# A change to a kernel

A Trainium2 kernel in Tile for eight cores. Each change is traced through the code before it is run; then its result is given, and at the end why.

## The inputs

From the reference program:

~~~python
kernel_name = 'mk_seq_preln_d1_jaxref_r8_e61fa3'
~~~

The reference program's inputs, by name, type and shape, before any split over the cores:

~~~text
L0_attn_chunk: bfloat16 [16, 512, 128]
L0_attn_Wq: bfloat16 [128, 128]
L0_attn_bq: bfloat16 [128]
L0_attn_Wk: bfloat16 [128, 128]
L0_attn_bk: bfloat16 [128]
L0_attn_Wv: bfloat16 [128, 128]
L0_attn_bv: bfloat16 [128]
L0_attn_Wo: bfloat16 [128, 128]
L0_attn_bo: bfloat16 [128]
L0_ffn_gate_w: bfloat16 [8, 128]
L0_ffn_gate_b: bfloat16 [8]
L0_ffn_w1: bfloat16 [8, 256, 128]
L0_ffn_b1: bfloat16 [8, 256]
L0_ffn_w3: bfloat16 [8, 256, 128]
L0_ffn_b3: bfloat16 [8, 256]
L0_ffn_w2: bfloat16 [8, 128, 128]
L0_ffn_b2: bfloat16 [8, 128]
L0_ffn_sw1: bfloat16 [256, 128]
L0_ffn_sb1: bfloat16 [256]
L0_ffn_sw3: bfloat16 [256, 128]
L0_ffn_sb3: bfloat16 [256]
L0_ffn_sw2: bfloat16 [128, 128]
L0_ffn_sb2: bfloat16 [128]
~~~

## The kernel

This version passes the check below.

~~~python
import concourse.bass as bass
from concourse import mybir
from concourse.dve_ops import TENSOR_MUL_SAT
BF = mybir.dt.bfloat16
F32 = mybir.dt.float32
A = mybir.AluOpType
F = mybir.ActivationFunctionType
AX = mybir.AxisListType
ALL = ("core_a", "core_b", "hbm")
ALPHA = 1.702
LIMIT = 7.0
def input_shard_spec():
    s = {"L0_attn_chunk": (ALL, None, None)}
    for n in ("w1", "w3", "w2"):
        s["L0_ffn_" + n] = (ALL, None, None)
    for n in ("b1", "b3"):
        s["L0_ffn_" + n] = (ALL, None)
    return s
def kernel(tc, ins, outs):
    nc = tc.nc
    out = outs[0]
    a = {k[len("L0_attn_"):]: v for k, v in ins.items() if k.startswith("L0_attn_")}
    f = {k[len("L0_ffn_"):]: v for k, v in ins.items() if k.startswith("L0_ffn_")}
    x = a["chunk"]
    NB = 2
    with tc.tile_pool(name="const", bufs=1) as cp, \
         tc.tile_pool(name="work", bufs=2) as wp, \
         tc.tile_pool(name="moe", bufs=4) as mp, \
         tc.tile_pool(name="psb", bufs=3, space=bass.MemoryType.PSUM) as pb, \
         tc.tile_pool(name="pss", bufs=2, space=bass.MemoryType.PSUM) as pss:
        def col(t):
            return t[:].unsqueeze(1)
        xs = []
        for b in range(NB):
            t = cp.tile([128, 4, 128], BF, name=f"x{b}")
            xs.append(t)
        nc.sync.dma_start(out=xs[0][:], in_=x[0].rearrange("(p c) d -> p c d", c=4))
        wa = cp.tile([128, 4, 128], BF, name="wa")
        ba = cp.tile([128, 3], BF, name="ba")
        nc.scalar.dma_start(out=wa[:, 3], in_=a["Wo"][:, :])
        nc.scalar.dma_start(out=wa[:, 2], in_=a["Wv"][:, :])
        nc.sync.dma_start(out=wa[:, 0], in_=a["Wq"][:, :])
        nc.sync.dma_start(out=wa[:, 1], in_=a["Wk"][:, :])
        nc.scalar.dma_start(out=ba[:, 2:3], in_=col(a["bv"]))
        nc.sync.dma_start(out=ba[:, 0:1], in_=col(a["bq"]))
        nc.sync.dma_start(out=ba[:, 1:2], in_=col(a["bk"]))
        nc.sync.dma_start(out=xs[1][:], in_=x[1].rearrange("(p c) d -> p c d", c=4))
        bob = cp.tile([128, 128], BF, name="bob")
        nc.gpsimd.dma_start(out=bob[:], in_=a["bo"][:].partition_broadcast(128))
        we = cp.tile([128, 2, 5, 128], BF, name="we")
        be = cp.tile([128, 2, 4], BF, name="be")
        nc.scalar.dma_start(out=we[:, 0, 0:2], in_=f["w1"][0].rearrange("(p t) d -> p t d", t=2))
        nc.sync.dma_start(out=we[:, 0, 2:4], in_=f["w3"][0].rearrange("(p t) d -> p t d", t=2))
        nc.scalar.dma_start(out=we[:, 0, 4], in_=f["w2"][0])
        nc.sync.dma_start(out=be[:, 0, 0:2], in_=f["b1"][0].rearrange("(p t) -> p t", t=2))
        nc.sync.dma_start(out=be[:, 0, 2:4], in_=f["b3"][0].rearrange("(p t) -> p t", t=2))
        nc.gpsimd.dma_start(out=we[:, 1, 0:2], in_=f["sw1"][:, :].rearrange("(p t) d -> p t d", t=2))
        nc.gpsimd.dma_start(out=we[:, 1, 2:4], in_=f["sw3"][:, :].rearrange("(p t) d -> p t d", t=2))
        nc.gpsimd.dma_start(out=we[:, 1, 4], in_=f["sw2"][:, :])
        nc.gpsimd.dma_start(out=be[:, 1, 0:2], in_=f["sb1"][:].rearrange("(p t) -> p t", t=2))
        nc.gpsimd.dma_start(out=be[:, 1, 2:4], in_=f["sb3"][:].rearrange("(p t) -> p t", t=2))
        gw = cp.tile([8, 128], BF, name="gw")
        nc.scalar.dma_start(out=gw[:], in_=f["gate_w"][:, :])
        gb = cp.tile([128, 8], BF, name="gb")
        nc.gpsimd.dma_start(out=gb[:], in_=f["gate_b"][:].partition_broadcast(128))
        b2 = cp.tile([9, 128], BF, name="b2")
        nc.sync.dma_start(out=b2[0:8, :], in_=f["b2"][:, :])
        nc.sync.dma_start(out=b2[8:9, :], in_=f["sb2"][:].unsqueeze(0))
        ident = cp.tile([128, 128], BF, name="ident")
        nc.gpsimd.memset(ident[:], 1.0)
        nc.gpsimd.affine_select(out=ident[:], in_=ident[:], compare_op=A.is_equal, fill=0.0, base=0,
                                pattern=[[-1, 128]], channel_multiplier=1)
        mask = cp.tile([128, 128], BF, name="mask")
        nc.gpsimd.memset(mask[:], 1.0)
        nc.gpsimd.affine_select(out=mask[:], in_=mask[:], compare_op=A.is_ge, fill=0.0, base=0,
                                pattern=[[1, 128]], channel_multiplier=-1)
        eps = cp.tile([128, 1], F32, name="eps")
        nc.vector.memset(eps[:], 1e-5)
        def transpose_to(dst, srcs, scale=None, eng="act"):
            n = len(srcs)
            pt = pss.tile([128, n, 128], BF, name="pt", tag="s")
            for i, s in enumerate(srcs):
                k = s.shape[0]
                nc.tensor.transpose(pt[:, i, 0:k], s, ident[0:k, 0:k])
            k = srcs[0].shape[0]
            if eng == "act":
                if scale is None:
                    nc.scalar.copy(dst, pt[:, :, 0:k])
                else:
                    nc.scalar.mul(dst, pt[:, :, 0:k], scale)
            else:
                nc.vector.tensor_copy(dst, pt[:, :, 0:k])
        def augment(dst, src, bias, n, eng):
            eng.tensor_tensor(dst[:, 0:n, 0:127], src[:, 0:n, 0:127],
                              src[:, 0:n, 127:128].to_broadcast([128, n, 127]), A.subtract)
            eng.tensor_copy(dst[:, 0:n, 127], bias)
        wqk = cp.tile([128, 2, 128], BF, name="wqk")
        augment(wqk, wa, ba[:, 0:2], 2, nc.vector)
        wqkT = cp.tile([128, 2, 128], BF, name="wqkT")
        transpose_to(wqkT[:], [wqk[:, 0], wqk[:, 1]], eng="dve")
        woT = cp.tile([128, 1, 128], BF, name="woT")
        transpose_to(woT[:], [wa[:, 3]])
        pvo = pss.tile([128, 129], F32, name="pvo", tag="s")
        nc.tensor.matmul(pvo[:, 0:128], woT[:, 0], wa[:, 2], start=True, stop=True, skip_group_check=True)
        nc.tensor.matmul(pvo[:, 128:129], woT[:, 0], ba[:, 2:3], start=True, stop=True, skip_group_check=True)
        vo = cp.tile([128, 1, 128], BF, name="vo")
        vcol = cp.tile([128, 2], F32, name="vcol")
        nc.vector.tensor_copy(vcol[:], pvo[:, 127:129])
        nc.vector.tensor_scalar(vo[:, 0, 0:127], pvo[:, 0:127], vcol[:, 0:1], None, A.subtract)
        nc.vector.tensor_copy(vo[:, 0, 127:128], vcol[:, 1:2])
        wvoT = cp.tile([128, 1, 128], BF, name="wvoT")
        transpose_to(wvoT[:], [vo[:, 0]])
        gwa = cp.tile([8, 1, 128], BF, name="gwa")
        nc.gpsimd.tensor_tensor(gwa[:, 0, 0:127], gw[:, 0:127], gw[:, 127:128].to_broadcast([8, 127]), A.subtract)
        nc.gpsimd.memset(gwa[:, 0, 127:128], 0.0)
        gwT = cp.tile([128, 1, 8], BF, name="gwT")
        transpose_to(gwT[:], [gwa[:, 0]], eng="dve")
        wx = cp.tile([128, 2, 4, 128], BF, name="wx")
        wT = cp.tile([128, 2, 5, 128], BF, name="wT")
        wall = cp.tile([128, 8, 640], BF, name="wall")
        for i in (0, 1):
            augment(wx[:, i], we[:, i], be[:, i], 4, nc.gpsimd)
            transpose_to(wT[:, i, 0:4], [wx[:, i, k] for k in range(4)])
            transpose_to(wT[:, i, 4:5], [we[:, i, 4]], scale=1.0 / ALPHA)
        mine = wT[:, 0].rearrange("p k f -> p (k f)")
        with tc.collective(replica_groups=[list(range(8))], shared_outs=[wall[:]], sems=1) as cc:
            (recv,) = cc.sems
            inc = cc.remote_dma_broadcast_einops(wall[:], mine, remote_sem=recv, repeat="R p f -> S p R f")
            cc.wait_inc(recv, inc, acquire=[wall[:]])
        def wexp(e, k):
            if e == 8:
                return wT[:, 1, k]
            return wall[:, e, 128 * k:128 * k + 128]
        def layernorm(dst, src, b, n):
            st = wp.tile([128, 4, 6], F32, name="st")
            mv = wp.tile([128, 4, 2], F32, name="mv")
            for c in range(4):
                nc.vector.bn_stats(st[:, c], src[:, c])
            for c in range(4):
                nc.vector.bn_aggr(mv[:, c], st[:, c])
            rs = wp.tile([128, 4], F32, name="rs")
            nc.scalar.activation(rs[:], mv[:, :, 1], F.Ln, bias=eps[:])
            nc.scalar.activation(rs[:], rs[:], F.Exp, scale=-0.5)
            for c in range(4):
                nc.vector.tensor_scalar(dst[:, c, 0:127], src[:, c, 0:127], mv[:, c, 0:1], rs[:, c:c + 1],
                                        A.subtract, A.mult)
        asb, vps, xn1, xn2 = [], [], [], []
        for b in range(NB):
            t = cp.tile([128, 4, 512], BF, name=f"asb{b}")
            for j in range(1, 4):
                nc.gpsimd.memset(t[:, j, 0:128 * j], 0.0)
            asb.append(t)
            t = cp.tile([128, 4, 129], BF, name=f"vp{b}")
            nc.gpsimd.memset(t[:, :, 128:129], 1.0)
            vps.append(t)
            t = cp.tile([128, 4, 128], BF, name=f"xn1{b}")
            nc.gpsimd.memset(t[:, :, 127:128], 1.0)
            xn1.append(t)
            t = cp.tile([128, 4, 128], BF, name=f"xn2{b}")
            nc.gpsimd.memset(t[:, :, 127:128], 1.0)
            xn2.append(t)
        x1s, xT2s, cwbs, cwTs = [], [], [], []
        for b in range(NB):
            xb = wp.tile([128, 4, 128], F32, name="xb")
            nc.gpsimd.tensor_tensor(xb[:], xs[b][:], bob[:].unsqueeze(1).to_broadcast([128, 4, 128]), A.add)
            layernorm(xn1[b], xs[b], b, 1)
            pt = pss.tile([128, 4, 128], BF, name="pt1", tag="s")
            for c in range(4):
                nc.tensor.transpose(pt[:, c], xn1[b][:, c], ident[:])
            xT = wp.tile([128, 512], BF, name="xT")
            nc.scalar.copy(xT[:].rearrange("d (p c) -> d c p", c=4), pt[:])
            z = pb.tile([128, 2, 512], F32, name="z", tag="b")
            for i in range(2):
                nc.tensor.matmul(z[:, i], wqkT[:, i], xT[:], start=True, stop=True)
            pv = pss.tile([128, 4, 128], F32, name="pv", tag="s")
            for j in range(4):
                nc.tensor.matmul(pv[:, j], xT[:, 128 * j:128 * j + 128], wvoT[:, 0], start=True, stop=True,
                                 skip_group_check=True)
            ez = wp.tile([128, 2, 512], BF, name="ez")
            nc.scalar.activation(ez[:], z[:], F.Exp)
            nc.vector.tensor_scalar(ez[:], ez[:], 1.0, None, A.min)
            qk = wp.tile([128, 2, 512], BF, name="qk")
            nc.vector.scalar_tensor_tensor(qk[:], z[:], 1.0, ez[:], A.add, A.max)
            nc.scalar.copy(vps[b][:, :, 0:128], pv[:])
            for h in range(2):
                pa = pb.tile([128, 1024], F32, name="pa", tag="b")
                for jj in range(2):
                    j = 2 * h + jj
                    nc.tensor.matmul(pa[:, 512 * jj + 128 * j:512 * jj + 512], qk[:, 1, 128 * j:128 * j + 128],
                                     qk[:, 0, 128 * j:512], start=True, stop=True)
                for jj in range(2):
                    j = 2 * h + jj
                    nc.vector.tensor_tensor(asb[b][:, j, 128 * j:128 * j + 128],
                                            pa[:, 512 * jj + 128 * j:512 * jj + 128 * j + 128], mask[:], A.mult)
                    if j < 3:
                        nc.scalar.copy(asb[b][:, j, 128 * j + 128:512], pa[:, 512 * jj + 128 * j + 128:512 * jj + 512])
            po = pb.tile([128, 4, 256], F32, name="po", tag="b")
            av = asb[b][:].rearrange("s j (p c) -> s j c p", c=4)
            for c in range(4):
                for j in range(4):
                    nc.tensor.matmul(po[:, c, 0:129], av[:, j, c], vps[b][:, j], start=(j == 0), stop=(j == 3),
                                     skip_group_check=True)
            rd = wp.tile([128, 4], F32, name="rd")
            nc.vector.tensor_scalar(rd[:], po[:, :, 128], 1e-6, None, A.add)
            nc.vector.reciprocal(rd[:], rd[:])
            x1 = cp.tile([128, 4, 128], F32, name=f"x1{b}")
            for c in range(4):
                nc.vector.scalar_tensor_tensor(x1[:, c], po[:, c, 0:128], rd[:, c:c + 1], xb[:, c], A.mult, A.add)
            x1s.append(x1)
            layernorm(xn2[b], x1, b, 2)
            pt = pss.tile([128, 4, 128], BF, name="pt2", tag="s")
            for c in range(4):
                nc.tensor.transpose(pt[:, c], xn2[b][:, c], ident[:])
            xT2 = cp.tile([128, 512], BF, name=f"xT2{b}")
            nc.scalar.copy(xT2[:].rearrange("d (c p) -> d c p", c=4), pt[:])
            xT2s.append(xT2)
            pg = pss.tile([128, 4, 8], F32, name="pg", tag="s")
            for c in range(4):
                nc.tensor.matmul(pg[:, c], xT2[:, 128 * c:128 * c + 128], gwT[:, 0], start=True, stop=True,
                                 skip_group_check=True)
            mx = wp.tile([128, 4], F32, name="mx")
            nc.vector.tensor_reduce(mx[:], pg[:], AX.X, A.max)
            sc = wp.tile([128, 4, 8], F32, name="sc")
            nc.vector.tensor_tensor(sc[:], pg[:], mx[:].unsqueeze(2).to_broadcast([128, 4, 8]), A.subtract)
            nc.scalar.activation(sc[:], sc[:], F.Exp)
            sm = wp.tile([128, 4], F32, name="sm")
            nc.vector.tensor_reduce(sm[:], sc[:], AX.X, A.add)
            nc.vector.reciprocal(sm[:], sm[:])
            nc.vector.tensor_tensor(sc[:], sc[:], sm[:].unsqueeze(2).to_broadcast([128, 4, 8]), A.mult)
            bi = wp.tile([128, 4, 8], F32, name="bi")
            nc.vector.tensor_tensor(bi[:], sc[:], gb[:].unsqueeze(1).to_broadcast([128, 4, 8]), A.add)
            m8 = wp.tile([128, 4, 8], F32, name="m8")
            for c in range(4):
                nc.vector.max(m8[:, c], bi[:, c])
            nc.vector.tensor_tensor(bi[:], bi[:], m8[:, :, 1:2].to_broadcast([128, 4, 8]), A.is_ge)
            cw = wp.tile([128, 4, 9], BF, name="cw")
            nc.vector.memset(cw[:, :, 8:9], 1.0)
            nc.vector.tensor_tensor(cw[:, :, 0:8], bi[:], sc[:], A.mult)
            pc = pss.tile([128, 4, 128], BF, name="pc", tag="s")
            for c in range(4):
                nc.tensor.transpose(pc[0:9, c], cw[:, c], ident[:])
            cwT = cp.tile([9, 512], BF, name=f"cwT{b}")
            nc.vector.tensor_copy(cwT[:].rearrange("e (c p) -> e c p", c=4), pc[0:9])
            cwTs.append(cwT)
            cwd = nc.dram_tensor(f"cwd{b}", [8, 512], BF)
            nc.sync.dma_start(out=cwd[:, :], in_=cwT[0:8, :])
            cwb = cp.tile([128, 8, 512], BF, name=f"cwb{b}")
            nc.sync.dma_start(out=cwb[:].rearrange("p e t -> p (e t)"),
                              in_=cwd[:, :].flatten().partition_broadcast(128))
            cwbs.append(cwb)
        for b in range(NB):
            y = pss.tile([128, 4, 128], F32, name=f"y{b}", tag="s")
            for i, e in enumerate([8, 0, 1, 2, 3, 4, 5, 6, 7]):
                h1 = pb.tile([128, 2, 512], F32, name="h1", tag="b")
                h3 = pb.tile([128, 2, 512], F32, name="h3", tag="b")
                for k in range(2):
                    nc.tensor.matmul(h1[:, k], wexp(e, k), xT2s[b][:], start=True, stop=True)
                for k in range(2):
                    nc.tensor.matmul(h3[:, k], wexp(e, 2 + k), xT2s[b][:], start=True, stop=True)
                t1 = mp.tile([128, 2, 512], BF, name="t1")
                nc.scalar.copy(t1[:], h1[:])
                gl = mp.tile([128, 2, 512], BF, name="gl")
                nc.vector.custom_op(TENSOR_MUL_SAT, out=gl[:, 0], in0=h3[:, 0], in1=t1[:, 0], s0=LIMIT, s1=-3.0e38)
                nc.vector.custom_op(TENSOR_MUL_SAT, out=gl[:, 1], in0=h3[:, 1], in1=t1[:, 1], s0=LIMIT, s1=-LIMIT)
                s = mp.tile([128, 512], BF, name="s")
                nc.scalar.activation(s[:], gl[:, 0], F.Silu, scale=ALPHA)
                if e < 8:
                    sd = mp.tile([128, 512], BF, name="sd")
                    nc.gpsimd.tensor_tensor(sd[:], s[:], cwbs[b][:, e], A.mult)
                else:
                    sd = s
                nc.vector.tensor_scalar(gl[:, 1], gl[:, 1], 1.0, None, A.add)
                at = mp.tile([128, 512], BF, name="at")
                nc.vector.tensor_tensor(at[:], sd[:], gl[:, 1], A.mult)
                for c in range(4):
                    nc.tensor.matmul(y[:, c], at[:, 128 * c:128 * c + 128], wexp(e, 4),
                                     start=(i == 0 and c == 0), stop=False, skip_group_check=True)
            for c in range(4):
                nc.tensor.matmul(y[:, c], cwTs[b][:, 128 * c:128 * c + 128], b2[:], start=False, stop=True,
                                 skip_group_check=True)
            yo = cp.tile([128, 512], BF, name=f"yo{b}")
            nc.vector.tensor_tensor(yo[:].rearrange("p (c d) -> p c d", c=4), y[:], x1s[b][:], A.add)
            every = cp.tile([128, 8, 512], BF, name=f"every{b}")
            with tc.collective(replica_groups=[list(range(8))], shared_outs=[every[:]], sems=1) as cc:
                (recv,) = cc.sems
                inc = cc.remote_dma_broadcast_einops(every[:], yo[:], remote_sem=recv, repeat="R p f -> S p R f")
                cc.wait_inc(recv, inc, acquire=[every[:]])
            ov = out[:, :, :].rearrange("(r b) (p c) d -> b p r (c d)", b=2, c=4)
            nc.sync.dma_start(out=ov[b], in_=every[:])
~~~

## The check

Each version is built for the chip and then run in the instruction-level simulator with its race detector on. The run must end, and the outputs must be finite and agree with the reference within bounds. A version can fail by a data race, a semaphore race, a deadlock, NaN or inf, wrong values, a read of memory that it has not written, or a refusal by the build. The simulator fills memory that was never written with NaN and refuses most reads of bytes that still belong to an earlier tile. Tile gives a tile its slot at its first write; tiles of one tag take their slots in the order in which the code first writes them, while other ready work may be reordered; a deadlock over slots is found when the kernel is built.

## Change 1, to the kernel above

~~~diff
--- before.py
+++ after.py
@@ -24,58 +24,77 @@
     x = a["chunk"]
     NB = 2
     with tc.tile_pool(name="const", bufs=1) as cp, \
-         tc.tile_pool(name="work", bufs=2) as wp, \
-         tc.tile_pool(name="moe", bufs=4) as mp, \
+         tc.tile_pool(name="moe", bufs=5) as mp, \
          tc.tile_pool(name="psb", bufs=3, space=bass.MemoryType.PSUM) as pb, \
          tc.tile_pool(name="pss", bufs=2, space=bass.MemoryType.PSUM) as pss:
         def col(t):
             return t[:].unsqueeze(1)
-        xs = []
-        for b in range(NB):
-            t = cp.tile([128, 4, 128], BF, name=f"x{b}")
-            xs.append(t)
-        nc.sync.dma_start(out=xs[0][:], in_=x[0].rearrange("(p c) d -> p c d", c=4))
-        wa = cp.tile([128, 4, 128], BF, name="wa")
-        ba = cp.tile([128, 3], BF, name="ba")
-        nc.scalar.dma_start(out=wa[:, 3], in_=a["Wo"][:, :])
-        nc.scalar.dma_start(out=wa[:, 2], in_=a["Wv"][:, :])
-        nc.sync.dma_start(out=wa[:, 0], in_=a["Wq"][:, :])
-        nc.sync.dma_start(out=wa[:, 1], in_=a["Wk"][:, :])
-        nc.scalar.dma_start(out=ba[:, 2:3], in_=col(a["bv"]))
-        nc.sync.dma_start(out=ba[:, 0:1], in_=col(a["bq"]))
-        nc.sync.dma_start(out=ba[:, 1:2], in_=col(a["bk"]))
-        nc.sync.dma_start(out=xs[1][:], in_=x[1].rearrange("(p c) d -> p c d", c=4))
-        bob = cp.tile([128, 128], BF, name="bob")
-        nc.gpsimd.dma_start(out=bob[:], in_=a["bo"][:].partition_broadcast(128))
-        we = cp.tile([128, 2, 5, 128], BF, name="we")
-        be = cp.tile([128, 2, 4], BF, name="be")
-        nc.scalar.dma_start(out=we[:, 0, 0:2], in_=f["w1"][0].rearrange("(p t) d -> p t d", t=2))
-        nc.sync.dma_start(out=we[:, 0, 2:4], in_=f["w3"][0].rearrange("(p t) d -> p t d", t=2))
-        nc.scalar.dma_start(out=we[:, 0, 4], in_=f["w2"][0])
-        nc.sync.dma_start(out=be[:, 0, 0:2], in_=f["b1"][0].rearrange("(p t) -> p t", t=2))
-        nc.sync.dma_start(out=be[:, 0, 2:4], in_=f["b3"][0].rearrange("(p t) -> p t", t=2))
-        nc.gpsimd.dma_start(out=we[:, 1, 0:2], in_=f["sw1"][:, :].rearrange("(p t) d -> p t d", t=2))
-        nc.gpsimd.dma_start(out=we[:, 1, 2:4], in_=f["sw3"][:, :].rearrange("(p t) d -> p t d", t=2))
-        nc.gpsimd.dma_start(out=we[:, 1, 4], in_=f["sw2"][:, :])
-        nc.gpsimd.dma_start(out=be[:, 1, 0:2], in_=f["sb1"][:].rearrange("(p t) -> p t", t=2))
-        nc.gpsimd.dma_start(out=be[:, 1, 2:4], in_=f["sb3"][:].rearrange("(p t) -> p t", t=2))
-        gw = cp.tile([8, 128], BF, name="gw")
-        nc.scalar.dma_start(out=gw[:], in_=f["gate_w"][:, :])
-        gb = cp.tile([128, 8], BF, name="gb")
-        nc.gpsimd.dma_start(out=gb[:], in_=f["gate_b"][:].partition_broadcast(128))
-        b2 = cp.tile([9, 128], BF, name="b2")
-        nc.sync.dma_start(out=b2[0:8, :], in_=f["b2"][:, :])
-        nc.sync.dma_start(out=b2[8:9, :], in_=f["sb2"][:].unsqueeze(0))
         ident = cp.tile([128, 128], BF, name="ident")
         nc.gpsimd.memset(ident[:], 1.0)
         nc.gpsimd.affine_select(out=ident[:], in_=ident[:], compare_op=A.is_equal, fill=0.0, base=0,
                                 pattern=[[-1, 128]], channel_multiplier=1)
-        mask = cp.tile([128, 128], BF, name="mask")
+        ones = cp.tile([2, 512], BF, name="ones")
+        nc.vector.memset(ones[:], 1.0)
+        neg1 = cp.tile([128, 1], F32, name="neg1")
+        nc.vector.memset(neg1[:], -1.0)
+        warm = cp.tile([128, 1], F32, name="warm")
+        nc.scalar.activation(warm[:], neg1[:], F.Exp)
+        brow = cp.tile([2, 2, 128], BF, name="brow")
+        nc.vector.memset(brow[:], 1.0)
+        xs = [cp.tile([128, 4, 128], BF, name=f"x{b}") for b in range(NB)]
+        wa = cp.tile([128, 4, 128], BF, name="wa")
+        bvc = cp.tile([128, 1], BF, name="bvc")
+        bob = cp.tile([128, 128], BF, name="bob")
+        we = cp.tile([128, 2, 5, 128], BF, name="we")
+        be = cp.tile([128, 2, 4], BF, name="be")
+        gw = cp.tile([8, 128], BF, name="gw")
+        gb = cp.tile([128, 8], BF, name="gb")
+        b2 = cp.tile([9, 128], BF, name="b2")
+        nc.sync.dma_start(out=xs[0][:], in_=x[0].rearrange("(p c) d -> p c d", c=4))
+        nc.scalar.dma_start(out=wa[:, 1], in_=a["Wk"][:, :])
+        nc.sync.dma_start(out=wa[:, 0], in_=a["Wq"][:, :])
+        nc.sync.dma_start(out=brow[0:1, 0], in_=a["bq"][:].unsqueeze(0))
+        nc.sync.dma_start(out=brow[0:1, 1], in_=a["bk"][:].unsqueeze(0))
+        nc.gpsimd.dma_start(out=wa[:, 3], in_=a["Wo"][:, :])
+        nc.gpsimd.dma_start(out=wa[:, 2], in_=a["Wv"][:, :])
+        nc.sync.dma_start(out=xs[1][:], in_=x[1].rearrange("(p c) d -> p c d", c=4))
+        nc.gpsimd.dma_start(out=bvc[:], in_=col(a["bv"]))
+        nc.gpsimd.dma_start(out=bob[:], in_=a["bo"][:].partition_broadcast(128))
+        nc.sync.dma_start(out=we[:, 0, 0:2], in_=f["w1"][0].rearrange("(p t) d -> p t d", t=2))
+        nc.sync.dma_start(out=we[:, 0, 2:4], in_=f["w3"][0].rearrange("(p t) d -> p t d", t=2))
+        nc.sync.dma_start(out=we[:, 0, 4], in_=f["w2"][0])
+        nc.sync.dma_start(out=be[:, 0, 0:2], in_=f["b1"][0].rearrange("(p t) -> p t", t=2))
+        nc.sync.dma_start(out=be[:, 0, 2:4], in_=f["b3"][0].rearrange("(p t) -> p t", t=2))
+        nc.sync.dma_start(out=we[:, 1, 0:2], in_=f["sw1"][:, :].rearrange("(p t) d -> p t d", t=2))
+        nc.sync.dma_start(out=we[:, 1, 2:4], in_=f["sw3"][:, :].rearrange("(p t) d -> p t d", t=2))
+        nc.sync.dma_start(out=we[:, 1, 4], in_=f["sw2"][:, :])
+        nc.sync.dma_start(out=be[:, 1, 0:2], in_=f["sb1"][:].rearrange("(p t) -> p t", t=2))
+        nc.sync.dma_start(out=be[:, 1, 2:4], in_=f["sb3"][:].rearrange("(p t) -> p t", t=2))
+        nc.sync.dma_start(out=gw[:], in_=f["gate_w"][:, :])
+        nc.sync.dma_start(out=gb[:], in_=f["gate_b"][:].partition_broadcast(128))
+        nc.sync.dma_start(out=b2[0:8, :], in_=f["b2"][:, :])
+        nc.sync.dma_start(out=b2[8:9, :], in_=f["sb2"][:].unsqueeze(0))
+        mask = cp.tile([128, 4, 128], BF, name="mask")
         nc.gpsimd.memset(mask[:], 1.0)
         nc.gpsimd.affine_select(out=mask[:], in_=mask[:], compare_op=A.is_ge, fill=0.0, base=0,
-                                pattern=[[1, 128]], channel_multiplier=-1)
-        eps = cp.tile([128, 1], F32, name="eps")
-        nc.vector.memset(eps[:], 1e-5)
+                                pattern=[[0, 4], [1, 128]], channel_multiplier=-1)
+        asb, vps, xn2 = [], [], []
+        for b in range(NB):
+            t = cp.tile([128, 4, 512], BF, name=f"asb{b}")
+            for j in range(1, 4):
+                nc.gpsimd.memset(t[:, j, 0:128 * j], 0.0)
+            asb.append(t)
+            t = cp.tile([128, 4, 129], BF, name=f"vp{b}")
+            nc.gpsimd.memset(t[:, :, 128:129], 1.0)
+            vps.append(t)
+            t = cp.tile([128, 4, 128], BF, name=f"xn2{b}")
+            nc.gpsimd.memset(t[:, :, 127:128], 1.0)
+            xn2.append(t)
+        cws = []
+        for b in range(NB):
+            t = cp.tile([128, 4, 9], BF, name=f"cw{b}")
+            nc.gpsimd.memset(t[:, :, 8:9], 1.0)
+            cws.append(t)
         def transpose_to(dst, srcs, scale=None, eng="act"):
             n = len(srcs)
             pt = pss.tile([128, n, 128], BF, name="pt", tag="s")
@@ -90,200 +109,239 @@
                     nc.scalar.mul(dst, pt[:, :, 0:k], scale)
             else:
                 nc.vector.tensor_copy(dst, pt[:, :, 0:k])
-        def augment(dst, src, bias, n, eng):
-            eng.tensor_tensor(dst[:, 0:n, 0:127], src[:, 0:n, 0:127],
-                              src[:, 0:n, 127:128].to_broadcast([128, n, 127]), A.subtract)
-            eng.tensor_copy(dst[:, 0:n, 127], bias)
-        wqk = cp.tile([128, 2, 128], BF, name="wqk")
-        augment(wqk, wa, ba[:, 0:2], 2, nc.vector)
         wqkT = cp.tile([128, 2, 128], BF, name="wqkT")
-        transpose_to(wqkT[:], [wqk[:, 0], wqk[:, 1]], eng="dve")
         woT = cp.tile([128, 1, 128], BF, name="woT")
-        transpose_to(woT[:], [wa[:, 3]])
-        pvo = pss.tile([128, 129], F32, name="pvo", tag="s")
-        nc.tensor.matmul(pvo[:, 0:128], woT[:, 0], wa[:, 2], start=True, stop=True, skip_group_check=True)
-        nc.tensor.matmul(pvo[:, 128:129], woT[:, 0], ba[:, 2:3], start=True, stop=True, skip_group_check=True)
-        vo = cp.tile([128, 1, 128], BF, name="vo")
-        vcol = cp.tile([128, 2], F32, name="vcol")
-        nc.vector.tensor_copy(vcol[:], pvo[:, 127:129])
-        nc.vector.tensor_scalar(vo[:, 0, 0:127], pvo[:, 0:127], vcol[:, 0:1], None, A.subtract)
-        nc.vector.tensor_copy(vo[:, 0, 127:128], vcol[:, 1:2])
-        wvoT = cp.tile([128, 1, 128], BF, name="wvoT")
-        transpose_to(wvoT[:], [vo[:, 0]])
-        gwa = cp.tile([8, 1, 128], BF, name="gwa")
-        nc.gpsimd.tensor_tensor(gwa[:, 0, 0:127], gw[:, 0:127], gw[:, 127:128].to_broadcast([8, 127]), A.subtract)
-        nc.gpsimd.memset(gwa[:, 0, 127:128], 0.0)
+        wvoT = cp.tile([128, 128], BF, name="wvoT")
+        bvo = cp.tile([1, 128], BF, name="bvo")
         gwT = cp.tile([128, 1, 8], BF, name="gwT")
-        transpose_to(gwT[:], [gwa[:, 0]], eng="dve")
         wx = cp.tile([128, 2, 4, 128], BF, name="wx")
         wT = cp.tile([128, 2, 5, 128], BF, name="wT")
         wall = cp.tile([128, 8, 640], BF, name="wall")
-        for i in (0, 1):
-            augment(wx[:, i], we[:, i], be[:, i], 4, nc.gpsimd)
+        def attn_prep():
+            transpose_to(wqkT[:], [wa[:, 0], wa[:, 1]])
+            transpose_to(woT[:], [wa[:, 3]])
+            pvo = pss.tile([128, 2, 128], F32, name="pvo", tag="s")
+            nc.tensor.matmul(pvo[:, 0], wa[:, 2], woT[:, 0], start=True, stop=True, skip_group_check=True)
+            nc.tensor.matmul(pvo[0:1, 1], bvc[:], woT[:, 0], start=True, stop=True, skip_group_check=True)
+            nc.scalar.copy(wvoT[:], pvo[:, 0])
+            nc.scalar.copy(bvo[:], pvo[0:1, 1])
+        def expert_prep(i):
+            nc.gpsimd.tensor_tensor(wx[:, i, :, 0:127], we[:, i, 0:4, 0:127],
+                                    we[:, i, 0:4, 127:128].to_broadcast([128, 4, 127]), A.subtract)
+            nc.gpsimd.tensor_copy(wx[:, i, :, 127], be[:, i])
+            yield
             transpose_to(wT[:, i, 0:4], [wx[:, i, k] for k in range(4)])
             transpose_to(wT[:, i, 4:5], [we[:, i, 4]], scale=1.0 / ALPHA)
-        mine = wT[:, 0].rearrange("p k f -> p (k f)")
-        with tc.collective(replica_groups=[list(range(8))], shared_outs=[wall[:]], sems=1) as cc:
-            (recv,) = cc.sems
-            inc = cc.remote_dma_broadcast_einops(wall[:], mine, remote_sem=recv, repeat="R p f -> S p R f")
-            cc.wait_inc(recv, inc, acquire=[wall[:]])
+            if i == 0:
+                mine = wT[:, 0].rearrange("p k f -> p (k f)")
+                with tc.collective(replica_groups=[list(range(8))], shared_outs=[wall[:]], sems=1) as cc:
+                    (recv,) = cc.sems
+                    inc = cc.remote_dma_broadcast_einops(wall[:], mine, remote_sem=recv, repeat="R p f -> S p R f")
+                    cc.wait_inc(recv, inc, acquire=[wall[:]])
+            yield
+        def gate_prep():
+            gwa = cp.tile([8, 1, 128], BF, name="gwa")
+            nc.gpsimd.tensor_tensor(gwa[:, 0, 0:127], gw[:, 0:127], gw[:, 127:128].to_broadcast([8, 127]), A.subtract)
+            nc.gpsimd.memset(gwa[:, 0, 127:128], 0.0)
+            transpose_to(gwT[:], [gwa[:, 0]])
         def wexp(e, k):
             if e == 8:
                 return wT[:, 1, k]
             return wall[:, e, 128 * k:128 * k + 128]
-        def layernorm(dst, src, b, n):
-            st = wp.tile([128, 4, 6], F32, name="st")
-            mv = wp.tile([128, 4, 2], F32, name="mv")
+        def layernorm(dst, src, tag, width, pool):
+            st = cp.tile([128, 4, 6], F32, name="st" + tag)
+            mv = cp.tile([128, 4, 2], F32, name="mv" + tag)
             for c in range(4):
                 nc.vector.bn_stats(st[:, c], src[:, c])
             for c in range(4):
                 nc.vector.bn_aggr(mv[:, c], st[:, c])
-            rs = wp.tile([128, 4], F32, name="rs")
-            nc.scalar.activation(rs[:], mv[:, :, 1], F.Ln, bias=eps[:])
-            nc.scalar.activation(rs[:], rs[:], F.Exp, scale=-0.5)
-            for c in range(4):
-                nc.vector.tensor_scalar(dst[:, c, 0:127], src[:, c, 0:127], mv[:, c, 0:1], rs[:, c:c + 1],
-                                        A.subtract, A.mult)
-        asb, vps, xn1, xn2 = [], [], [], []
-        for b in range(NB):
-            t = cp.tile([128, 4, 512], BF, name=f"asb{b}")
-            for j in range(1, 4):
-                nc.gpsimd.memset(t[:, j, 0:128 * j], 0.0)
-            asb.append(t)
-            t = cp.tile([128, 4, 129], BF, name=f"vp{b}")
-            nc.gpsimd.memset(t[:, :, 128:129], 1.0)
-            vps.append(t)
-            t = cp.tile([128, 4, 128], BF, name=f"xn1{b}")
-            nc.gpsimd.memset(t[:, :, 127:128], 1.0)
-            xn1.append(t)
-            t = cp.tile([128, 4, 128], BF, name=f"xn2{b}")
-            nc.gpsimd.memset(t[:, :, 127:128], 1.0)
-            xn2.append(t)
-        x1s, xT2s, cwbs, cwTs = [], [], [], []
-        for b in range(NB):
-            xb = wp.tile([128, 4, 128], F32, name="xb")
+            rs = cp.tile([128, 4], F32, name="rs" + tag)
+            nc.gpsimd.tensor_scalar(rs[:], mv[:, :, 1], 1e-5, -0.5, A.add, A.pow)
+            if pool:
+                tmp = cp.tile([128, 4, 128], F32, name="lt" + tag)
+                nc.gpsimd.tensor_tensor(tmp[:], src[:], mv[:, :, 0:1].to_broadcast([128, 4, 128]), A.subtract)
+                nc.gpsimd.tensor_tensor(dst[:, :, 0:width], tmp[:, :, 0:width],
+                                        rs[:].unsqueeze(2).to_broadcast([128, 4, width]), A.mult)
+            else:
+                for c in range(4):
+                    nc.vector.tensor_scalar(dst[:, c, 0:width], src[:, c, 0:width], mv[:, c, 0:1], rs[:, c:c + 1],
+                                            A.subtract, A.mult)
+        x1s, xT2s, cwbs, cwTs = [None] * 2, [None] * 2, [None] * 2, [None] * 2
+        last_exp = []
+        def attention(b):
+            xn1 = cp.tile([128, 4, 128], BF, name=f"xn1{b}")
+            layernorm(xn1, xs[b], f"a{b}", 128, b == 1)
+            yield
+            xb = cp.tile([128, 4, 128], F32, name=f"xb{b}")
             nc.gpsimd.tensor_tensor(xb[:], xs[b][:], bob[:].unsqueeze(1).to_broadcast([128, 4, 128]), A.add)
-            layernorm(xn1[b], xs[b], b, 1)
             pt = pss.tile([128, 4, 128], BF, name="pt1", tag="s")
             for c in range(4):
-                nc.tensor.transpose(pt[:, c], xn1[b][:, c], ident[:])
-            xT = wp.tile([128, 512], BF, name="xT")
+                nc.tensor.transpose(pt[:, c], xn1[:, c], ident[:])
+            xT = cp.tile([128, 512], BF, name=f"xT{b}")
             nc.scalar.copy(xT[:].rearrange("d (p c) -> d c p", c=4), pt[:])
+            yield
             z = pb.tile([128, 2, 512], F32, name="z", tag="b")
             for i in range(2):
-                nc.tensor.matmul(z[:, i], wqkT[:, i], xT[:], start=True, stop=True)
+                nc.tensor.matmul(z[:, i], brow[:, i], ones[:], start=True, stop=False)
+                nc.tensor.matmul(z[:, i], wqkT[:, i], xT[:], start=False, stop=True)
+            ez = cp.tile([128, 2, 512], BF, name=f"ez{b}")
+            nc.scalar.activation(ez[:], z[:], F.Exp, bias=neg1[:])
+            qk = cp.tile([128, 2, 512], BF, name=f"qk{b}")
+            nc.vector.scalar_tensor_tensor(qk[:], z[:], 1.0, ez[:], A.max, A.min)
+            yield
             pv = pss.tile([128, 4, 128], F32, name="pv", tag="s")
             for j in range(4):
-                nc.tensor.matmul(pv[:, j], xT[:, 128 * j:128 * j + 128], wvoT[:, 0], start=True, stop=True,
+                nc.tensor.matmul(pv[:, j], ones[0:1, 0:128], bvo[:], start=True, stop=False, skip_group_check=True)
+                nc.tensor.matmul(pv[:, j], xT[:, 128 * j:128 * j + 128], wvoT[:], start=False, stop=True,
                                  skip_group_check=True)
-            ez = wp.tile([128, 2, 512], BF, name="ez")
-            nc.scalar.activation(ez[:], z[:], F.Exp)
-            nc.vector.tensor_scalar(ez[:], ez[:], 1.0, None, A.min)
-            qk = wp.tile([128, 2, 512], BF, name="qk")
-            nc.vector.scalar_tensor_tensor(qk[:], z[:], 1.0, ez[:], A.add, A.max)
             nc.scalar.copy(vps[b][:, :, 0:128], pv[:])
-            for h in range(2):
-                pa = pb.tile([128, 1024], F32, name="pa", tag="b")
-                for jj in range(2):
-                    j = 2 * h + jj
-                    nc.tensor.matmul(pa[:, 512 * jj + 128 * j:512 * jj + 512], qk[:, 1, 128 * j:128 * j + 128],
-                                     qk[:, 0, 128 * j:512], start=True, stop=True)
-                for jj in range(2):
-                    j = 2 * h + jj
-                    nc.vector.tensor_tensor(asb[b][:, j, 128 * j:128 * j + 128],
-                                            pa[:, 512 * jj + 128 * j:512 * jj + 128 * j + 128], mask[:], A.mult)
-                    if j < 3:
-                        nc.scalar.copy(asb[b][:, j, 128 * j + 128:512], pa[:, 512 * jj + 128 * j + 128:512 * jj + 512])
+            yield
+            pd = pss.tile([128, 4, 128], F32, name="pd", tag="s")
+            for j in range(4):
+                nc.tensor.matmul(pd[:, j], qk[:, 1, 128 * j:128 * j + 128], qk[:, 0, 128 * j:128 * j + 128],
+                                 start=True, stop=True, skip_group_check=True)
+            po2 = pb.tile([128, 2, 512], F32, name="po2", tag="b")
+            offs = [po2[:, 0, 0:384], po2[:, 1, 0:256], po2[:, 1, 256:384]]
+            for j in range(3):
+                nc.tensor.matmul(offs[j], qk[:, 1, 128 * j:128 * j + 128], qk[:, 0, 128 * j + 128:512],
+                                 start=True, stop=True, skip_group_check=True)
+            diag = asb[b][:].rearrange("s j t -> s (j t)")
+            diag = bass.AP(diag.tensor, diag.offset, [list(diag.ap[0]), [640, 4], [1, 128]])
+            nc.vector.tensor_tensor(diag, pd[:], mask[:], A.mult)
+            for j in range(3):
+                nc.scalar.copy(asb[b][:, j, 128 * j + 128:512], offs[j])
+            yield
             po = pb.tile([128, 4, 256], F32, name="po", tag="b")
             av = asb[b][:].rearrange("s j (p c) -> s j c p", c=4)
             for c in range(4):
                 for j in range(4):
                     nc.tensor.matmul(po[:, c, 0:129], av[:, j, c], vps[b][:, j], start=(j == 0), stop=(j == 3),
                                      skip_group_check=True)
-            rd = wp.tile([128, 4], F32, name="rd")
+            rd = cp.tile([128, 4], F32, name=f"rd{b}")
             nc.vector.tensor_scalar(rd[:], po[:, :, 128], 1e-6, None, A.add)
             nc.vector.reciprocal(rd[:], rd[:])
             x1 = cp.tile([128, 4, 128], F32, name=f"x1{b}")
             for c in range(4):
                 nc.vector.scalar_tensor_tensor(x1[:, c], po[:, c, 0:128], rd[:, c:c + 1], xb[:, c], A.mult, A.add)
-            x1s.append(x1)
-            layernorm(xn2[b], x1, b, 2)
+            x1s[b] = x1
+            yield
+            layernorm(xn2[b], x1, f"b{b}", 127, b == 1)
             pt = pss.tile([128, 4, 128], BF, name="pt2", tag="s")
             for c in range(4):
                 nc.tensor.transpose(pt[:, c], xn2[b][:, c], ident[:])
             xT2 = cp.tile([128, 512], BF, name=f"xT2{b}")
             nc.scalar.copy(xT2[:].rearrange("d (c p) -> d c p", c=4), pt[:])
-            xT2s.append(xT2)
+            xT2s[b] = xT2
+            yield
             pg = pss.tile([128, 4, 8], F32, name="pg", tag="s")
             for c in range(4):
                 nc.tensor.matmul(pg[:, c], xT2[:, 128 * c:128 * c + 128], gwT[:, 0], start=True, stop=True,
                                  skip_group_check=True)
-            mx = wp.tile([128, 4], F32, name="mx")
+            mx = cp.tile([128, 4], F32, name=f"mx{b}")
             nc.vector.tensor_reduce(mx[:], pg[:], AX.X, A.max)
-            sc = wp.tile([128, 4, 8], F32, name="sc")
+            sc = cp.tile([128, 4, 8], F32, name=f"sc{b}")
             nc.vector.tensor_tensor(sc[:], pg[:], mx[:].unsqueeze(2).to_broadcast([128, 4, 8]), A.subtract)
-            nc.scalar.activation(sc[:], sc[:], F.Exp)
-            sm = wp.tile([128, 4], F32, name="sm")
+            last_exp.append(nc.scalar.activation(sc[:], sc[:], F.Exp))
+            sm = cp.tile([128, 4], F32, name=f"sm{b}")
             nc.vector.tensor_reduce(sm[:], sc[:], AX.X, A.add)
             nc.vector.reciprocal(sm[:], sm[:])
             nc.vector.tensor_tensor(sc[:], sc[:], sm[:].unsqueeze(2).to_broadcast([128, 4, 8]), A.mult)
-            bi = wp.tile([128, 4, 8], F32, name="bi")
+            bi = cp.tile([128, 4, 8], F32, name=f"bi{b}")
             nc.vector.tensor_tensor(bi[:], sc[:], gb[:].unsqueeze(1).to_broadcast([128, 4, 8]), A.add)
-            m8 = wp.tile([128, 4, 8], F32, name="m8")
+            m8 = cp.tile([128, 4, 8], F32, name=f"m8{b}")
             for c in range(4):
                 nc.vector.max(m8[:, c], bi[:, c])
             nc.vector.tensor_tensor(bi[:], bi[:], m8[:, :, 1:2].to_broadcast([128, 4, 8]), A.is_ge)
-            cw = wp.tile([128, 4, 9], BF, name="cw")
-            nc.vector.memset(cw[:, :, 8:9], 1.0)
+            cw = cws[b]
             nc.vector.tensor_tensor(cw[:, :, 0:8], bi[:], sc[:], A.mult)
+            yield
             pc = pss.tile([128, 4, 128], BF, name="pc", tag="s")
             for c in range(4):
                 nc.tensor.transpose(pc[0:9, c], cw[:, c], ident[:])
             cwT = cp.tile([9, 512], BF, name=f"cwT{b}")
-            nc.vector.tensor_copy(cwT[:].rearrange("e (c p) -> e c p", c=4), pc[0:9])
-            cwTs.append(cwT)
+            nc.scalar.copy(cwT[:].rearrange("e (c p) -> e c p", c=4), pc[0:9])
+            cwTs[b] = cwT
             cwd = nc.dram_tensor(f"cwd{b}", [8, 512], BF)
             nc.sync.dma_start(out=cwd[:, :], in_=cwT[0:8, :])
             cwb = cp.tile([128, 8, 512], BF, name=f"cwb{b}")
             nc.sync.dma_start(out=cwb[:].rearrange("p e t -> p (e t)"),
                               in_=cwd[:, :].flatten().partition_broadcast(128))
-            cwbs.append(cwb)
-        for b in range(NB):
-            y = pss.tile([128, 4, 128], F32, name=f"y{b}", tag="s")
-            for i, e in enumerate([8, 0, 1, 2, 3, 4, 5, 6, 7]):
-                h1 = pb.tile([128, 2, 512], F32, name="h1", tag="b")
-                h3 = pb.tile([128, 2, 512], F32, name="h3", tag="b")
+            cwbs[b] = cwb
+            yield
+        def step(g, n=1):
+            for _ in range(n):
+                next(g, None)
+        a0, a1 = attention(0), attention(1)
+        p0, p1 = expert_prep(0), expert_prep(1)
+        step(a0)
+        attn_prep()
+        step(a0, 2)
+        step(a1, 1)
+        step(p0, 1)
+        step(a0, 2)
+        step(p0, 1)
+        step(a1, 2)
+        step(a0, 1)
+        step(p1, 2)
+        gate_prep()
+        step(a1, 2)
+        step(a0, 1)
+        step(a1, 1)
+        step(a0, 1)
+        step(a0, 20)
+        step(a1, 20)
+        def unit(b, y, q, experts, first):
+            n = 512 // len(experts)
+            lo = 256 * q
+            h1 = pb.tile([128, 2, 512], F32, name="h1", tag="b")
+            h3 = pb.tile([128, 2, 512], F32, name="h3", tag="b")
+            rhs = xT2s[b][:, lo:lo + n]
+            for w0, h in ((0, h1), (2, h3)):
                 for k in range(2):
-                    nc.tensor.matmul(h1[:, k], wexp(e, k), xT2s[b][:], start=True, stop=True)
-                for k in range(2):
-                    nc.tensor.matmul(h3[:, k], wexp(e, 2 + k), xT2s[b][:], start=True, stop=True)
-                t1 = mp.tile([128, 2, 512], BF, name="t1")
-                nc.scalar.copy(t1[:], h1[:])
-                gl = mp.tile([128, 2, 512], BF, name="gl")
-                nc.vector.custom_op(TENSOR_MUL_SAT, out=gl[:, 0], in0=h3[:, 0], in1=t1[:, 0], s0=LIMIT, s1=-3.0e38)
-                nc.vector.custom_op(TENSOR_MUL_SAT, out=gl[:, 1], in0=h3[:, 1], in1=t1[:, 1], s0=LIMIT, s1=-LIMIT)
-                s = mp.tile([128, 512], BF, name="s")
-                nc.scalar.activation(s[:], gl[:, 0], F.Silu, scale=ALPHA)
-                if e < 8:
-                    sd = mp.tile([128, 512], BF, name="sd")
-                    nc.gpsimd.tensor_tensor(sd[:], s[:], cwbs[b][:, e], A.mult)
-                else:
-                    sd = s
-                nc.vector.tensor_scalar(gl[:, 1], gl[:, 1], 1.0, None, A.add)
-                at = mp.tile([128, 512], BF, name="at")
-                nc.vector.tensor_tensor(at[:], sd[:], gl[:, 1], A.mult)
-                for c in range(4):
-                    nc.tensor.matmul(y[:, c], at[:, 128 * c:128 * c + 128], wexp(e, 4),
-                                     start=(i == 0 and c == 0), stop=False, skip_group_check=True)
-            for c in range(4):
+                    for i, e in enumerate(experts):
+                        nc.tensor.matmul(h[:, k, n * i:n * i + n], wexp(e, w0 + k), rhs, start=True, stop=True,
+                                         skip_group_check=True)
+            t1 = mp.tile([128, 2, 512], BF, name="t1")
+            nc.scalar.copy(t1[:], h1[:])
+            gl = mp.tile([128, 2, 512], BF, name="gl")
+            nc.vector.custom_op(TENSOR_MUL_SAT, out=gl[:], in0=h3[:], in1=t1[:], s0=LIMIT, s1=-3.0e38)
+            s = mp.tile([128, 512], BF, name="s")
+            nc.scalar.activation(s[:], gl[:, 0], F.Silu, scale=ALPHA)
+            if experts[0] < 8:
+                sd = mp.tile([128, 512], BF, name="sd")
+                e0 = experts[0]
+                nc.gpsimd.tensor_tensor(sd[:].rearrange("p (e t) -> p e t", t=n), s[:].rearrange("p (e t) -> p e t", t=n),
+                                        cwbs[b][:, e0:e0 + len(experts), lo:lo + n], A.mult)
+            else:
+                sd = s
+            nc.vector.tensor_scalar(gl[:, 1], gl[:, 1], -LIMIT, 1.0, A.max, A.add)
+            at = mp.tile([128, 512], BF, name="at")
+            nc.vector.tensor_tensor(at[:], sd[:], gl[:, 1], A.mult)
+            for i, e in enumerate(experts):
+                for c in range(n // 128):
+                    nc.tensor.matmul(y[:, lo // 128 + c], at[:, n * i + 128 * c:n * i + 128 * c + 128], wexp(e, 4),
+                                     start=(first and c == 0), stop=False, skip_group_check=True)
+        def finish(b, y, c0, c1):
+            for c in range(c0, c1):
                 nc.tensor.matmul(y[:, c], cwTs[b][:, 128 * c:128 * c + 128], b2[:], start=False, stop=True,
                                  skip_group_check=True)
-            yo = cp.tile([128, 512], BF, name=f"yo{b}")
-            nc.vector.tensor_tensor(yo[:].rearrange("p (c d) -> p c d", c=4), y[:], x1s[b][:], A.add)
-            every = cp.tile([128, 8, 512], BF, name=f"every{b}")
+            n = 128 * (c1 - c0)
+            yo = cp.tile([128, n], BF, name=f"yo{b}{c0}")
+            nc.vector.tensor_tensor(yo[:].rearrange("p (c d) -> p c d", d=128), y[:, c0:c1], x1s[b][:, c0:c1], A.add)
+            every = cp.tile([128, 8, n], BF, name=f"every{b}{c0}")
             with tc.collective(replica_groups=[list(range(8))], shared_outs=[every[:]], sems=1) as cc:
                 (recv,) = cc.sems
                 inc = cc.remote_dma_broadcast_einops(every[:], yo[:], remote_sem=recv, repeat="R p f -> S p R f")
                 cc.wait_inc(recv, inc, acquire=[every[:]])
-            ov = out[:, :, :].rearrange("(r b) (p c) d -> b p r (c d)", b=2, c=4)
-            nc.sync.dma_start(out=ov[b], in_=every[:])
+            ov = out[:, :, :].rearrange("(r b) (p c) d -> b p r c d", b=2, c=4)
+            nc.sync.dma_start(out=ov[b][:, :, c0:c1], in_=every[:].rearrange("p r (c d) -> p r c d", d=128))
+        for b in range(NB):
+            y = pss.tile([128, 4, 128], F32, name=f"y{b}", tag="s")
+            unit(b, y, 0, [8], True)
+            for q in range(2):
+                for e in range(0, 8, 2):
+                    unit(b, y, q, [e, e + 1], False)
+                if b == 1:
+                    finish(b, y, 2 * q, 2 * q + 2)
+            if b == 0:
+                finish(b, y, 0, 4)
~~~

### Trace

1. Hunks in order.
 - Pools: `work` is gone and `moe` goes to 5 buffers. `psb` (3) and `pss` (2) stay.
 - Loads: queues are reassigned. New tiles are `ones`, `neg1`, `warm`, `brow` and `bvc`; `mask` is widened to `[128,4,128]`; `eps` and `ba` are dropped.
 - Hoisted memsets fill `asb`, `vps`, `xn2` and `cws`.
 - Preparation becomes `attn_prep`, `expert_prep` and `gate_prep`, with `wvoT` formed differently and `bvo` as a new tile.
 - `layernorm` uses Pool `pow`, and for b=1 Pool arithmetic.
 - `attention` becomes a generator with bias matmuls, `pd`, `po2` and a hand-built `diag` access pattern.
 - `unit` takes expert pairs by token half, and `finish` splits the b=1 output.

2. PSUM space. `psb` holds 3 slots of `[128,2,512]` F32, 4 KiB or two banks each, so six banks. `pss` tiles are at most 2 KiB, so two banks. The total is eight. `po2` takes 4 KiB and `pd` takes 2 KiB, so both fit their tags. SBUF: `moe` costs 5 × 7168 = 35840 bytes. The largest const tiles (`cwb` 16 KiB, `every` 16 KiB, `wall` 10 KiB, `asb` 8 KiB) leave the sum far below 208 KiB.

3. Does the generator order read anything before it exists? `attention` has nine segments S1 to S9. The calls give a0 S1, `attn_prep`, a0 S2-S3, a1 S1, p0 first half, a0 S4-S5, p0 second half, a1 S2-S3, a0 S6, all of p1, `gate_prep`, a1 S4-S5, a0 S7, a1 S6, a0 S8, a0 S9, then the rest of a1. `wqkT` precedes S3, `bvo` and `wvoT` precede S4, `gwT` precedes S8. By the time `unit` runs, `xT2s`, `cwbs`, `cwTs` and `x1s` hold no `None`. `eps` has no remaining reader.

4. Slots. The first writes of tag "b" run z0, po2_0, z1, po0, po2_1, po1, h1, h3 and so on. po0 takes the slot of z0, whose readers (`ez`, `qk`) come earlier in the code. po2_1 takes po2_0's slot, freed by the three copies in S5, also earlier. In tag "s" every tile's consumer lies in the same segment, and `y0`, `y1` come last, one in each slot. No tile waits for something that needs itself.

5. Bias row of z. `brow` is set to 1.0 everywhere, then row 0 gets bq and bk by DMA into the memset tile, a tracked overwrite. `brow[:, i]` is `[2,128]` and `ones` is `[2,512]`, so the first matmul yields bias + 1 and the second adds Wq·xn. Each `z[:, i]` fills a bank of its own, so one start cannot clear the other's bits. Then `ez = exp(z'-1)` and `qk = min(max(z',1), ez)`. For z = z'-1 above zero, exp(z) ≥ z+1 gives z+1; below zero it gives exp(z). That equals the former max(z+1, min(exp z, 1)).

6. Dropping `augment` for attention: does xn1 still match? Its width is now 128 and there is no ones column, so raw Wq and Wk apply to the whole normalised row, with bias added separately. `xn2` keeps width 127 and its column of ones, matching the subtracted expert and gate weights.

7. Value path. `pvo[:, 0]` = Wvᵀ·Woᵀ, which is (Wo·Wv)ᵀ with the input on partitions: what `rhs=wvoT[:]` needs. `pvo[0:1, 1]` = bvᵀWoᵀ, a row `[1,128]`, and `ones[0:1, 0:128]` with `bvo[:]` spreads it over 128 tokens.

8. pv shares one bank among four groups, each with `start=True`. Could the start of j=1 clear bits that group 0 still needs? In code order group 0 gets its start and its only accumulate before j=1 starts; the Trainium skill's PSUM page states that a start clears bits and not data, and that matmuls complete in program order. Tile gives two TensorE instructions in one bank queue order, so the bias matmul of j=1 does not jump ahead.

9. Diagonal. Flat row of `asb` is 2048 elements; `[640, 4], [1, 128]` starts at 0, 640, 1280, 1920, and the last run ends at 2048. 640j is 512j + 128j, the block `[j, 128j]`. The partition entry is kept from `diag.ap[0]`, so dim 0 alone carries partitions. Zero memsets cover `0:128j` and the copies cover `128j+128:512`, so all of `asb` is written. `offs` widths 384, 256, 128 match `qk[:, 0, 128*j+128:512]`; j=1 and j=2 sit in bank 1 at 0..256 and 256..384 and neither accumulates. The pattern uses the tile's own `diag.tensor`, so the read in `av` remains connected to it as far as the lines show.

10. Is the Pool legal in `layernorm`? Its operands are `dst`, `mv`, `src`, `tmp`, `rs`, all SBUF; `x1` is SBUF too. `pow` of a positive variance plus 1e-5 to -0.5 gives the former exp(-0.5 ln). The Trainium skill does not say whether `pow` is available on Pool, so this is a small open point.

11. `unit`. For `[8]`: n=512, lo=0, and only c=0 has `start`; it clears the bank and c=1..3 overwrite on clear bits. For q=0, experts 0,1: n=256, h columns 0:256 and 256:512, `cwbs[b][:, 0:2, 0:256]` against `s` seen as two runs of 256, y columns 0 and 1. Middle trip q=0, `[4, 5]`: same columns. Last q=1, `[6, 7]`: lo=256, y columns 2 and 3, `at` ends at 512. All inside their tiles.

12. Merged clamp. Both halves first get min(h1·h3, 7) with floor -3e38; the second half then gets `-LIMIT, 1.0, A.max, A.add`. That is the earlier ±7 clamp plus one. `custom_op` has one PSUM input, `h3`, and one SBUF input, which is allowed.

13. `finish(1, y, 0, 2)` reads y columns 0:2 while q=1 will write 2:4 of that bank. Is this a collision? Tile serialises a same-bank pair on two engines, so the DVE add and the later matmuls are ordered. Columns 2:3 keep expert 8's partial sum and set bits, since no later start touches the bank. `every10` and `every12` are separate tiles with their own semaphores, and `ov[b][:, :, c0:c1]` covers disjoint output columns.

14. The three-way `rearrange` into `p r c d` has 128, 8, 2 or 4, and 128 on both sides. All cores issue the collectives in the same code order.

15. Weighing: no fault was followed to a failure. The riskiest new access is the early read of `y` for b=1; its bank is ordered by Tile and its sums are complete by the `stop=True` matmuls in `finish`. Residual doubt rests on Pool `pow` and the hand-built pattern, and the forecast is that the version will pass.

Verdict before the run: it passes the check (chance of passing: 82 in 100).

### Result

The version was refused by the build.

~~~text
AssertionError: tensor_scalar on nc.gpsimd: op0=add and op1=pow must each be one of bypass, add, subtract, mult, max, min, is_equal, is_gt, is_ge, is_le, is_lt, the Pool engine's TENSOR_SCALAR op set (neuron-cc: NCC_IXCG966 "Instruction engine check failed (Pool)"; a bit-vector op pair is a Vector-engine-only form there, NCC_IBIR766). not_equal and the bit-vector ops run on nc.vector.tensor_scalar; divide, pow, mod and abs_max on neither engine's tensor_scalar
~~~

## Trying a fix

The message refuses a `tensor_scalar` on `nc.gpsimd` whose op pair is `op0=add` and `op1=pow`. The only line with that pair is `nc.gpsimd.tensor_scalar(rs[:], mv[:, :, 1], 1e-5, -0.5, A.add, A.pow)` in `layernorm`. It is built first when `step(a0)` runs segment S1, before any result exists. Change 1 put it in place of the two ScalarE activations; step 10 left `pow` on Pool open. The message adds that neither engine's `tensor_scalar` takes `pow`, so moving the line to `nc.vector` would not help. A repair must supply (variance + 1e-5) to the power -0.5 from accepted operations. Exp(-0.5 ln(variance + eps)) did so in the passing kernel, with the `eps` tile that the change dropped. No other printed line uses `pow`, and the other Pool arithmetic uses add, subtract and mult.

~~~diff
--- before.py
+++ after.py
@@ -36,4 +36,6 @@
         ones = cp.tile([2, 512], BF, name="ones")
         nc.vector.memset(ones[:], 1.0)
+        eps = cp.tile([128, 1], F32, name="eps")
+        nc.vector.memset(eps[:], 1e-5)
         neg1 = cp.tile([128, 1], F32, name="neg1")
         nc.vector.memset(neg1[:], -1.0)
@@ -157,5 +159,6 @@
                 nc.vector.bn_aggr(mv[:, c], st[:, c])
             rs = cp.tile([128, 4], F32, name="rs" + tag)
-            nc.gpsimd.tensor_scalar(rs[:], mv[:, :, 1], 1e-5, -0.5, A.add, A.pow)
+            nc.scalar.activation(rs[:], mv[:, :, 1], F.Ln, bias=eps[:])
+            nc.scalar.activation(rs[:], rs[:], F.Exp, scale=-0.5)
             if pool:
                 tmp = cp.tile([128, 4, 128], F32, name="lt" + tag)
~~~

The refused op pair disappears, and both replacement activations and the `eps` tile stood in the version that passed. `eps` adds 4 bytes of data per partition, and `rs` keeps its shape and readers, so no slot order changes. What remains is a second fault hidden by the early refusal: the hand-built `diag` pattern, the widened `affine_select`, or the single `custom_op` over both halves. The traced indices and bank counts hold, so passing is likely. Chance of passing: 83 in 100.

The patched version passed the check.

The run confirms that the build accepts the patched version and that its outputs pass; it was not run on a chip. The patch cures the fault for the check, since the refused op pair is gone and `rs` is still computed. It gives up one part of the change: `rs` returns from the Pool engine to ScalarE, through `F.Ln` and `F.Exp`. The other parts of the change stay, and no other place needs mending.

## Why change 1 failed

The operation set of `tensor_scalar` on the Pool engine decides this case, and the rule comes from the build's message: each operation of the pair has to be in that set. Operands in SBUF and correct arithmetic do not make an operation outside it legal. Before the change, `F.Ln` with `bias=eps[:]` and `F.Exp` with `scale=-0.5` formed the same value on ScalarE, so `layernorm` needed no power operation on any engine.

On a chip. The build refuses this version, so no program exists and nothing reaches a chip.

The trace in hindsight. Step 10 stood on the faulty line and left it unproven. It checked that the operands lie in SBUF and that the arithmetic matches, then called the availability of `pow` on Pool "a small open point", and step 15 still forecast a pass. The printed code offered a warning: the passing kernel uses no `A.pow` at all and reaches the same value through `F.Ln` and `F.Exp`, so nothing vouched for the new form. The exact list is known from the message.

Step 8's argument that code order keeps pv's groups apart holds: Tile may reorder ready work, and the bias matmul of j=1 needs only `ones` and `bvo` as inputs, but Tile gives two TensorE instructions in one bank of `pv` queue order. The patched version keeps those lines and passed. Step 14's "three-way `rearrange`" has four output dimensions. Step 2's `moe` sum holds: 2048 + 2048 + 3 × 1024 = 7168 bytes per buffer, times five.

To carry over. When a change moves arithmetic into a `tensor_scalar` with an operation the passing kernel never used, check that operation against the allowed set for that instruction and engine; per the message, `pow` is refused in `tensor_scalar` on both Pool and Vector.
